# A change to a kernel

A Trainium2 kernel in raw Bass. Each change is traced through the code before it is run; then its result is given, and at the end why.

## The inputs

The reference program's inputs, by name, type and shape:

~~~text
x: float32 [4, 1024, 256]
ctx_1024: float32 [4, 77, 256]
L0_attn_Wq: float32 [256, 256]
L0_attn_Wk: float32 [256, 256]
L0_attn_Wv: float32 [256, 256]
L0_attn_Wb: float32 [256, 4]
L0_attn_conv_q_w: float32 [256, 4]
L0_attn_conv_k_w: float32 [256, 4]
L0_attn_conv_v_w: float32 [256, 4]
L0_attn_local_w: float32 [256, 7]
L0_attn_mid_w: float32 [256, 25]
L0_attn_r_w1: float32 [312, 624]
L0_attn_r_b1: float32 [624]
L0_attn_r_w2: float32 [624, 16]
L0_attn_r_b2: float32 [16]
L0_attn_mix_w: float32 [4, 64]
L0_attn_onorm_w: float32 [64]
L0_attn_Wo: float32 [256, 256]
L0_xattn_wq: float32 [256, 256]
L0_xattn_wk: float32 [256, 256]
L0_xattn_wv: float32 [256, 256]
L0_xattn_wo: float32 [256, 256]
L0_xattn_rel_bias: float32 [32, 16]
L0_ffn_w1: float32 [1024, 256]
L0_ffn_b1: float32 [1024]
L0_ffn_w2: float32 [256, 1024]
L0_ffn_b2: float32 [256]
L1_attn_k: float32 [2048, 256]
L1_attn_v: float32 [2048, 256]
L1_xattn_g_norm: float32 [256]
L1_xattn_null_kv: float32 [2, 64]
L1_xattn_Wq: float32 [256, 1024]
L1_xattn_Wkv: float32 [256, 2048]
L1_xattn_q_scale: float32 [64]
L1_xattn_k_scale: float32 [64]
L1_xattn_Wout: float32 [1024, 256]
L1_xattn_g_out: float32 [256]
L1_ffn_signatures_raw: float32 [64, 256]
L1_ffn_knot_values: float32 [8]
L1_ffn_temperature: float32 [1]
L1_ffn_compress_w1: float32 [256, 64]
L1_ffn_compress_b1: float32 [64]
L1_ffn_compress_w2: float32 [64, 2]
L1_ffn_compress_b2: float32 [2]
L1_ffn_spline_w1: float32 [64, 2, 16]
L1_ffn_spline_b1: float32 [64, 16]
L1_ffn_spline_w2: float32 [64, 16, 1]
L1_ffn_spline_b2: float32 [64, 1]
L1_ffn_directions: float32 [64, 256]
L1_ffn_norm_gamma: float32 [256]
L1_ffn_norm_beta: float32 [256]
L1_ffn_output_scale: float32 [1]
~~~

## The kernel

This version passes the check below. Parts that the changes do not touch are left out, as marked.

~~~python
from contextlib import ExitStack
import numpy as np
import concourse.bass as bass
from concourse import mybir
F32 = mybir.dt.float32
BF16 = mybir.dt.bfloat16
I32 = mybir.dt.int32
ALU = mybir.AluOpType
ACT = mybir.ActivationFunctionType
X = mybir.AxisListType.X
P = 128
NB = 4
# ... lines 13 to 16 left out
G = NB * P
# ... lines 18 to 21 left out
KL = 7
KM = 25
HV = KM - 1
PT = 12
# ... lines 26 to 81 left out
def decoder(nc, A, out, upto):
    ctx = ExitStack()
    with ctx:
# ... lines 85 to 141 left out
        S = sb("S", [P, NB, 2, P])
# ... lines 143 to 150 left out
        pool_step, act_step, dve_step = sem("pool_step"), sem("act_step"), sem("dve_step")
# ... lines 152 to 206 left out
        with s1:
# ... lines 208 to 240 left out
            with nc.Block() as block:
                @block.sync
                def _(sp):
                    for dst, src, done in all_loads[0::2]:
                        sp.dma_start(dst, src, allow_slow_non_contiguous=True).then_inc(done, 16)
# ... lines 246 to 293 left out
                def _(act):
                    for dst, src, done in all_loads[1::2]:
                        act.dma_start(dst, src, allow_slow_non_contiguous=True).then_inc(done, 16)
# ... lines 297 to 408 left out
        def norm_stats(dve, do, src, stats=True):
# ... lines 410 to 421 left out
        def layer_norm(dve, do, dst, src, signal=None, stats=True):
# ... lines 423 to 456 left out
        def delta_attention(t):
            st = ExitStack()
            with st:
# ... lines 460 to 577 left out
                branch = sb("branch", [P, 2, ND, G], F32, sQ)
# ... lines 579 to 583 left out
                with sC:
                    gp, m1, t0, up, uc, pp, pc, xp, xc = (lsem(n) for n in (
                        "kk_made", "pair_blocks", "T_start", "T_turned", "U_copied", "P_made", "P_copied", "X_made", "T_grown"))
                    jobs = [(w, c, k, kk, wt) for w, kk, k0, wt in ((0, KL, 0, localw), (1, KM, PT, midw)) for k in range(k0, kk) for c in range(ND)]
                    taps_p, prod_r = lsem("taps_added"), lsem("tap_products")
                    prod = sb("prod", [P, ND, G], F32, sC)
                    early = xb[:, :, :].rearrange("p (c k) d -> p c (k d)", c=ND)
                    def tap(eng, dst, c, k, kk, wt, first):
                        a = dst.rearrange("p (b l) -> p b l", b=NB)
                        v = vh[:, c, :, HV - (kk - 1) + k:HV - (kk - 1) + k + P]
                        if first:
                            return eng.tensor_scalar(a, v, wt[:, c, k:k + 1], None, ALU.mult)
                        return eng.scalar_tensor_tensor(a, v, wt[:, c, k:k + 1], a, ALU.mult, ALU.add)
                    slots = len(LEVELS) * NB * 2
                    def grown(m, s):
                        return m.rearrange("p h (n two s) -> p h n two s", two=2, s=s)[:, :, :, 0, :]
                    with nc.Block() as block:
                        @block.tensor
                        def _(pe):
                            for b in range(NB):
                                for h in range(H):
                                    r = slice((h % 2) * DH, (h % 2 + 1) * DH)
                                    m = pe.matmul(PS[:, 2 * b + h % 2, (h // 2) * P:(h // 2 + 1) * P], kq[r, b, h // 2, 0:P], kq[r, b, h // 2, 0:P], start=True, stop=True)
                                m.then_inc(gp, 1)
                            def turn_T(b, n):
                                pe.wait_ge(xc if n else t0, (n - 1) * NB + b + 1 if n else b + 1)
                                for h in range(H):
                                    m = pe.transpose(PS[:, 2 * b + 1, h * P:(h + 1) * P], T[b][:, h, :], ident[:, :])
                                m.then_inc(up, 1)
                            def products(b, n, s):
                                for h in range(H):
                                    m = pe.matmul(PS[:, 2 * b, h * 64:(h + 1) * 64].rearrange("p (h n s) -> p h n s", h=1, s=s), KU[:, b, h, :],
                                                  grown(T[b][:, h:h + 1, :], s), start=True, stop=True)
                                m.then_inc(pp, 1)
                            def corrections(b, n):
                                pe.wait_ge(pc, n * NB + b + 1)
                                pe.wait_ge(uc, n * NB + b + 1)
                                for h in range(H):
                                    m = pe.matmul(PS[:, 2 * b, 256 + h * 64:256 + (h + 1) * 64], U[:, b, h, :], W[b][:, h, :], start=True, stop=True)
                                m.then_inc(xp, 1)
                            first, second = range(0, NB // 2), range(NB // 2, NB)
                            for b in first:
                                turn_T(b, 0)
                            for n, s in enumerate(LEVELS):
                                for b in first:
                                    products(b, n, s)
                                for b in second:
                                    turn_T(b, n)
                                for b in first:
                                    corrections(b, n)
                                for b in second:
                                    products(b, n, s)
                                for b in first:
                                    turn_T(b, n + 1)
                                for b in second:
                                    corrections(b, n)
                            for b in second:
                                turn_T(b, len(LEVELS))
                        @block.scalar
                        def _(act):
                            do = Steps(act, act_step, counts)
                            def product(k):
                                for c in range(ND):
                                    if k > 1:
                                        act.wait_ge(taps_p, ND * (k - 2) + c + 1)
                                    dst = (prod if k else early)[:, c, :].rearrange("p (b l) -> p b l", b=NB)
                                    do(act.activation(dst, vh[:, c, :, HV - (KM - 1) + k:HV - (KM - 1) + k + P], ACT.Copy, scale=midw[:, c, k:k + 1]), prod_r, lag=1)
                            for n in range(len(LEVELS) + 1):
                                for b in range(NB):
                                    act.wait_ge(up, n * NB + b + 1)
                                    do(act.activation(U[:, b, :, :].rearrange("p h n -> p (h n)"), PS[:, 2 * b + 1, :], ACT.Copy), uc)
                                    k = (n * NB + b) // 2
                                    if b % 2 and k < PT:
                                        product(k)
                        @block.gpsimd
                        def _(pool):
                            do = Steps(pool, pool_step, counts)
                            for b in range(NB):
                                pool.wait_ge(m1, b + 1)
                                do(pool.tensor_tensor(T[b], T[b], bc(nbeta[:, b, :], P), ALU.mult))
                                do(pool.tensor_tensor(T[b], T[b], rows(ident[:, :], H), ALU.add), t0)
                            for k in range(PT):
                                for c in range(ND):
                                    pool.wait_ge(prod_r, ND * k + c + 1)
                                    if k:
                                        do(pool.tensor_tensor(early[:, c, :], early[:, c, :], prod[:, c, :], ALU.add), taps_p, lag=1)
                        @block.vector
                        def _(dve):
                            do = Steps(dve, dve_step, counts)
                            done = [0, 0]
                            def conv():
# ... lines 675 to 681 stand in the diff
                                for dst, mask, sig in ((KU[:, b, :, :], maskU, None), (T[b], mask1, m1)):
                                    for k in range(2):
                                        kk = PS[:, 2 * b + k, 0:2 * P].rearrange("p (a n) -> p a n", a=2)
                                        do(dve.tensor_tensor(dst[:, k:H:2, :], kk, rows(mask[:, :], 2), ALU.mult), sig if k else None, lag=3)
                            for n, s in enumerate(LEVELS):
                                for pair in (range(0, NB // 2), range(NB // 2, NB)):
# ... lines 688 to 700 stand in the diff
                sD = ExitStack()
                with sD:
                    R = xb
                    u = O4[:, :, 2, :]
                    aT = KU
                    kqm, am = lsem("kq_made"), lsem("kq_masked")
                    ks, rd, um, ucp, om, ocp, sp_, bt = (lsem(n) for n in ("kS_made", "r_ready", "u_made", "u_copied", "o_made", "o_copied", "S_made", "branch_turned"))
                    with nc.Block() as block:
                        @block.tensor
                        def _(pe):
                            for b in range(NB):
                                for h in range(H):
                                    r = slice((h % 2) * DH, (h % 2 + 1) * DH)
                                    m = pe.matmul(PS[:, 2 * b + h % 2, (h // 2) * P:(h // 2 + 1) * P], kq[r, b, h // 2, 0:P], kq[r, b, h // 2, P:2 * P], start=True, stop=True)
                                m.then_inc(kqm, 1)
                            for b in range(NB):
                                pe.wait_ge(am, b + 1)
                                for pr in range(2):
                                    m = pe.matmul(PS[:, 2 * b, pr * P:(pr + 1) * P], kq[:, b, pr, 0:P], S[:, b, pr, :], start=True, stop=True)
                                m.then_inc(ks, 1)
                            for b in range(NB):
                                pe.wait_ge(rd, b + 1)
                                for h in range(H):
                                    m = pe.matmul(PS[:, 2 * b, 256 + h * DH:256 + (h + 1) * DH], U[:, b, h, :], R[:, b, h * DH:(h + 1) * DH], start=True, stop=True)
                                m.then_inc(um, 1)
                            for b in range(NB):
                                pe.wait_ge(ucp, b + 1)
                                for pr in range(2):
                                    pe.matmul(PS[:, 2 * b + 1, pr * P:(pr + 1) * P], kq[:, b, pr, P:2 * P], S[:, b, pr, :], start=True, stop=False, skip_group_check=True)
                                    for h in (2 * pr, 2 * pr + 1):
                                        m = pe.matmul(PS[:, 2 * b + 1, h * DH:(h + 1) * DH], aT[:, b, h, :], u[:, b, h * DH:(h + 1) * DH], start=False, stop=h % 2 == 1, skip_group_check=True)
                                m.then_inc(om, 1)
                                for pr in range(2):
                                    m = pe.matmul(PS[:, 2 * b + 1, 256 + pr * P:256 + (pr + 1) * P], kt[:, b, pr * P:(pr + 1) * P], u[:, b, pr * P:(pr + 1) * P], start=True, stop=True)
                                m.then_inc(sp_, 1)
                            for b in range(NB):
                                for w in range(2):
                                    for c in range(ND):
                                        m = pe.transpose(PS[:, 2 * b, (w * ND + c) * P:(w * ND + c + 1) * P], branch[:, w, c, b * P:(b + 1) * P], ident[:, :])
                                m.then_inc(bt, 1)
                        @block.scalar
                        def _(act):
                            do = Steps(act, act_step, counts)
                            for b in range(NB):
                                act.wait_ge(um, b + 1)
                                do(act.activation(u[:, b, :], PS[:, 2 * b, 256:512], ACT.Copy), ucp, lag=1)
                            for b in range(NB):
                                act.wait_ge(sp_, b + 1)
                                do(act.activation(O4[:, b, 2, :], PS[:, 2 * b + 1, 0:256], ACT.Copy), ocp, lag=1)
                            for b in range(NB):
                                act.wait_ge(bt, b + 1)
                                do(act.activation(O4[:, b, 0:2, :].rearrange("p w n -> p (w n)"), PS[:, 2 * b, :], ACT.Copy), lag=1)
                        @block.vector
                        def _(dve):
                            do = Steps(dve, dve_step, counts)
                            for b in range(NB):
                                dve.wait_ge(kqm, b + 1)
                                for k in range(2):
                                    do(dve.tensor_tensor(aT[:, b, k:H:2, :], PS[:, 2 * b + k, 0:2 * P].rearrange("p (a n) -> p a n", a=2), rows(maskI[:, :], 2), ALU.mult),
                                       am if k else None, lag=3)
                            for b in range(NB):
                                dve.wait_ge(ks, b + 1)
                                do(dve.tensor_tensor(R[:, b, :], O4[:, b, 3, :], PS[:, 2 * b, 0:D], ALU.subtract))
                                v = R[:, b, :].rearrange("p (h d) -> p h d", h=H)
                                do(dve.tensor_tensor(v, v, bc(beta[:, b, :], DH), ALU.mult), rd)
                            for b in range(NB):
                                dve.wait_ge(ocp, b + 1)
                                for k in range(2):
                                    r = slice(k * DH, (k + 1) * DH)
                                    dS = PS[r, 2 * b + 1, 256:512].rearrange("p (a n) -> p a n", a=2)[:, :, k * DH:(k + 1) * DH]
                                    do(dve.tensor_tensor(S[r, b, :, k * DH:(k + 1) * DH], S[r, b, :, k * DH:(k + 1) * DH], dS, ALU.add), lag=3)
                sQ.close()
                fT = tb("fT", [NF * H, G])
                sE = ExitStack()
                with sE:
                    sqs = sb("sqs", [P, NOUT * H, DH], F32, sE)
                    crs = sb("crs", [P, 2, 6, D], F32, sE)
                    sm = sb("sm", [P, NB, NOUT * H], F32, sE)
                    s2_ = sb("s2_", [P, NB, NOUT * H], F32, sE)
                    F = sb("F", [P, NB, NF, H], F32, sE)
# ... lines 781 to 1584 left out
~~~

## The check

Each version is built for the chip and then run in the instruction-level simulator with its race detector on. The run must end, and the outputs must be finite and agree with the reference within bounds. A version can fail by a data race, a semaphore race, a deadlock, NaN or inf, wrong values, a read of memory that it has not written, or a refusal by the build. The simulator fills memory that was never written with NaN and refuses most reads of bytes that still belong to an earlier tile. The race detector takes semaphore waits and drains, with what follows from them, as order. Queue order serves between TensorE's matmuls and transposes, except in the row-tile case below; on another engine it does not order a compute instruction's write after an earlier compute instruction's read, whatever the distance. It also counts as data races, when nothing orders them, two engines on one PSUM bank and 32-partition quadrant, reads included; two matmuls from different row tiles of one tiling mode into one bank and quadrant; and two Pool instructions in which different Q7 cores both read or both write the same 16 partitions, the cores being counted from each operand's start partition. A wait on an engine's compute instruction covers its earlier compute instructions. Most reads of SBUF or PSUM bytes last written under another tensor's name are refused, padding included.

## Change 1, to the kernel above

~~~diff
--- before.py
+++ after.py
@@ -675,7 +675,7 @@
                                 done[0] += 1
                                 while done[1] * slots < len(jobs) * done[0]:
                                     w, c, k, kk, wt = jobs[done[1]]
-                                    do(tap(dve, branch[:, w, c, :], c, k, kk, wt, k == (PT if w else 0)), lag=1)
+                                    do(tap(dve, branch[:, w, c, :], c, k, kk, wt, k == (PT if w else 0)), lag=0 if done[1] == len(jobs) - 1 else 1)
                                     done[1] += 1
                             for b in range(NB):
                                 dve.wait_ge(gp, b + 1)
@@ -688,13 +688,15 @@
                                     for b in pair:
                                         dve.wait_ge(pp, n * NB + b + 1)
                                         do(dve.tensor_tensor(W[b], PS[:, 2 * b, 0:256].rearrange("p (h n) -> p h n", h=H), bc(nbeta[:, b, :], 64), ALU.mult), pc)
-                                        conv()
+                                    conv()
+                                    conv()
                                     for b in pair:
                                         dve.wait_ge(xp, n * NB + b + 1)
                                         e = grown(T[b], s)
                                         mask = rows(pairs[:, n, :], H).rearrange("p h (n s) -> p h n s", s=s)
                                         do(dve.copy_predicated(e, mask, PS[:, 2 * b, 256:512].rearrange("p (h n s) -> p h n s", h=H, s=s)), xc)
-                                        conv()
+                                    conv()
+                                    conv()
                             dve.wait_ge(taps_p, ND * (PT - 1))
                             do(dve.tensor_tensor(branch[:, 1, :, :], branch[:, 1, :, :], early, ALU.add))
                             do(dve.tensor_copy(vh[:, :, :, 0:HV], vh[:, :, :, P:P + HV]))
~~~

### Trace

1. Hunk 1 alters only the `lag` argument of `do(tap(...))` inside `conv()`: 0 for the job with index `len(jobs) - 1`, 1 otherwise. It touches `branch`, `vh`, the tap weights and the step semaphore behind `Steps`. Hunk 2 takes `conv()` out of the `W[b]` loop and puts two calls after it, then does the same for the `copy_predicated` loop. It touches the order of taps relative to `W`, `T`, PSUM banks 2b, and signals `pc` and `xc`.

2. Does the number of `conv()` calls still reach the end of `jobs`? `slots = len(LEVELS) * NB * 2` is 8 per level. Each of the two pairs has two blocks, so before there were 2 + 2 calls per pair. After there are again 2 + 2, hence 8 per level. Every tap is still issued.

3. Numbers for the pacing: the branch transposes fill `(w * ND + c) * P` of a 512-column bank with w in 0..1, so ND = 2. Jobs are 7·2 + (25 − 12)·2 = 40. `LEVELS` is not printed; n·s = 64 columns suggests 6 or 7 levels. With 48 slots, call 1 issues job 0 (0 < 40), call 2 issues job 1 (48 < 80), and five of six calls carry a tap. Job 39 needs 39·48 = 1872 < 40·d, so d = 47. With 56 slots, 2184 < 40·d gives d = 55. Either way the last tap falls in the last call but one and the final call issues none.

4. The body of `Steps` is left out. Its use fits a wait, after or at an instruction, for every step but the last `lag`. The Trainium skill's VectorE page says that the engine's drain does not make a same-engine read after write safe, so the order must come from these waits.

5. Can two taps now run back to back on the same bytes? The list is ordered k outer, c inner, so neighbours are c = 0, 1, 0, 1, also across the change from w = 0 (ending c = 1) to w = 1 (starting c = 0). Jobs i and i + 1 write different `branch[:, w, c, :]`. Job i + 2 accumulates onto job i; lag 1 on job i + 1 already demands that job i be complete. At most two taps come in a row anyway, and then a `W` or `copy_predicated` with default lag follows. The accumulation chain stays ordered.

6. The tail: before, job 39 came in call 47, after the copy for b = 2, and the copy for b = 3, with `xc` and default lag, stood between it and `tensor_tensor(branch[:, 1, :, :], ...)`. After, calls 47 and 48 both follow the copy for b = 3, so only `dve.wait_ge(taps_p, ND * (PT - 1))` stands between. That semaphore comes from Pool and says nothing about job 39. Is the read of `branch[:, 1, 1, :]` unordered? Hunk 1 answers: when job 39 is passed, `done[1]` is still 39, since the increment comes after, so `lag=0` is chosen and the step is waited in full. That wait covers job 38 as well.

7. Neighbouring `W[b]` operations, b = 0 then 1: outputs `W[0]`, `W[1]`, PSUM banks 0 and 2, a shared read of `nbeta`. Nothing overlaps. The two copies write `T[0]` and `T[1]` from banks 0 and 2, again disjoint. A tap left pending at lag 1 before the next `W` touches only `branch`, `vh` and the tap weights, in SBUF, and neither `W` nor `T` shares those bytes by the printed names.

8. Could the moved taps close a wait cycle? `conv()` contains no foreign wait and no named signal. DVE still waits `pp` for both blocks of a pair, signals `pc`, then waits `xp`, in the old order. TensorE issues `products` for the first pair before its `turn_T` for the second and `corrections`; for n = 0, `pp` reaches 2 with no tap needed. At the last level the second pair's `corrections` need `pc` and `uc`. Removing taps from between only makes `pc` earlier for the second block.

9. `vh` is overwritten by `tensor_copy(vh[:, :, :, 0:HV], ...)`. DVE tap reads are finished through job 39's full wait and the add's own default wait; ScalarE's reads for `product` feed Pool's last `taps_p`, which DVE waits for at 22. Operands, shapes and allocations are unchanged, so the build has nothing new to check.

10. Weighing: no certain fault was found. The riskiest new access is the add's read of `branch[:, 1, 1, :]` directly after the last tap, and `lag=0 if done[1] == len(jobs) - 1 else 1` closes it. What remains open is the unseen body of `Steps`, whose printed uses fit this reading. The forecast is a pass.

Verdict before the run: it passes the check (chance of passing: 94 in 100).

### Result

The version passed the check.

## Why change 1 passed

A near version failed with a data race:

~~~text
RaceCondition: Single-core race (core 0)
READ(branch) without proper synchronization with prior op WRITE(branch) which is DVE instruction #231, but this READ is only synchronized with DVE instructions through #230.
[cut]
~~~

From that version to this one:

~~~diff
--- before.py
+++ after.py
@@ -676,5 +676,5 @@
                                 while done[1] * slots < len(jobs) * done[0]:
                                     w, c, k, kk, wt = jobs[done[1]]
-                                    do(tap(dve, branch[:, w, c, :], c, k, kk, wt, k == (PT if w else 0)), lag=1)
+                                    do(tap(dve, branch[:, w, c, :], c, k, kk, wt, k == (PT if w else 0)), lag=0 if done[1] == len(jobs) - 1 else 1)
                                     done[1] += 1
                             for b in range(NB):
~~~

The place most likely to break is the last tap. After the regrouping both final `conv()` calls follow the last `copy_predicated`, so no DVE step with the default lag stands between the last tap and `do(dve.tensor_tensor(branch[:, 1, :, :], branch[:, 1, :, :], early, ALU.add))`. The only wait printed between them, `dve.wait_ge(taps_p, ND * (PT - 1))`, concerns Pool's additions and does not cover that tap.

`lag=0 if done[1] == len(jobs) - 1 else 1` keeps it right: `done[1]` is incremented after the test, so the last job, index 39, gets lag 0 and is waited for in full.

The near version differs only there, with a plain `lag=1`. Its message has a read of `branch` synchronized with DVE through #230 while the write is #231, one instruction short. That read is likely the final add and #231 the last tap; the message prints no id for the read. In the kernel before the change, the last tap was followed by the last `copy_predicated` with its default lag before the add.

The rule, that queue order on DVE does not order a read after a write, is stated by the VectorE page of the Trainium skill and agrees with the message; the stale read on a chip is not run.

The trace in hindsight. Step 6 decided it: it names the read of `branch`, the lost step between, and the lag that closes it; the near version's message confirms the danger. The recount holds: 40 jobs, 8 calls per level, job 39 in call 47 of 48 or 55 of 56.

One loose spot is step 5, "then a `W` or `copy_predicated` with default lag follows": at the very end the add follows instead, as step 6 says. Step 4 inferred the body of `Steps`, which is left out, and step 3 guessed the number of levels. The result settles the doubt left in step 10: lag 0 does order the last tap before the add, in the checker.

To carry over. When steps waited with a lag are regrouped in a Bass kernel, find the first reader of the last lagged write and check that a full wait on that write, a later step on the same engine that is waited for, or a drain still stands between them.
